# A change to a kernel

A Trainium2 kernel in raw Bass. Each change is traced through the code before it is run; then its result is given, and at the end why.

## The inputs

From the reference program:

~~~python
kernel_name = 'mk_macaron_d1_jaxref_r8_0dd04a'
~~~

The reference program's inputs, by name, type and shape:

~~~text
L0_attn_x: float32 [1, 2048, 128]
L0_attn_in_w: float32 [128, 512]
L0_attn_conv_w: float32 [256, 1, 4]
L0_attn_conv_b: float32 [256]
L0_attn_x_proj_w: float32 [256, 96]
L0_attn_dt_w: float32 [64, 256]
L0_attn_dt_b: float32 [256]
L0_attn_A_log: float32 [256, 16]
L0_attn_D: float32 [256]
L0_attn_out_w: float32 [256, 128]
L0_attn_norm_w: float32 [128]
L0_ffn_Wqkv: float32 [6, 128, 3072]
L0_ffn_q_scale: float32 [6, 64]
L0_ffn_k_scale: float32 [6, 64]
L0_ffn_Wo: float32 [6, 1024, 128]
L0_ffn_ln_g: float32 [6, 128]
L0_ffn_ln_b: float32 [6, 128]
L0_ffn_W1: float32 [6, 128, 682]
L0_ffn_b1: float32 [6, 682]
L0_ffn_W2: float32 [6, 341, 128]
L0_ffn_b2: float32 [6, 128]
~~~

## The kernel

This version passes the check below. Parts that the changes do not touch are left out, as marked.

~~~python
import numpy as np
import concourse.bass as bass
from concourse import mybir
from contextlib import ExitStack
F32 = mybir.dt.float32
F32R = mybir.dt.float32r
BF16 = mybir.dt.bfloat16
ALU = mybir.AluOpType
ACT = mybir.ActivationFunctionType
AX = mybir.AxisListType
L = 2048
D = 128
NT = 16
NL = 6
N = NT * NL
RAMP = 28
H = 16
UNITS = N // 4 + 1
CH = [(0, 128), (128, 128), (256, 85)]
EXP_LN = 6
TG = 8
P_G, P_B, P_B2, P_BA, P_BG = 0, 1, 2, 3, 6
NP = 9
M_NW, M_CB, M_D, M_CW, M_AL = 0, 1, 3, 5, 13
NM = 45
def build(nc, xT, consts, wqk, wvo, w1, w2, lpar, qks, mpar, in_w, xp_w, dt_w, out_w, out):
    ctx = ExitStack()
    with ctx:
        def sb(name, shape, dt=F32):
            return ctx.enter_context(nc.sbuf_tensor(name, shape, dt))
        def sem(name):
            return ctx.enter_context(nc.semaphore("s_" + name))
# ... lines 33 to 39 stand in the diff
        MP = sb("MP", [128, NM])
        TAB = sb("TAB", [128, TG, 4, 64])
        SS = sb("SS", [128, 2, 32])
        SL = sb("SL", [128, 2, 32])
        RN = sb("RN", [128, 2, 32])
        MX = sb("MX", [128, 2, 16])
        SM = sb("SM", [128, 2, 16])
        RI = sb("RI", [128, 2, 16])
        WH, WL = sb("WH", [128, 4096], F32R), sb("WL", [128, 4096], F32R)
        XH, XL = sb("XH", [128, 1536], F32R), sb("XL", [128, 1536], F32R)
        W1H, W1L = sb("W1H", [128, 682], F32R), sb("W1L", [128, 682], F32R)
        XNH, XNL = sb("XNH", [128, 512], F32R), sb("XNL", [128, 512], F32R)
        ARENA = sb("ARENA", [128, 33762])
        VT1 = sb("VT1", [128, 2048])
        MD = nc.dram_tensor("MD", (NL, 128, 2048), F32, kind="Internal").ap()
        EB = sb("EB", [128, 3])
        eps, lnb, eps2 = EB[:, 0:1], EB[:, 1:2], EB[:, 2:3]
        PS = ctx.enter_context(nc.psum_tensor("PS", [128, 4, 1024], F32))
        PSB = PS[:, :, :].rearrange("p s (h n) -> p (s h) n", h=2)
        top = [0]
        def take(n):
            top[0] += n
            assert top[0] <= 33762, top[0]
            return ARENA[:, top[0] - n:top[0]]
        def heads(ap, n=H):
            return ap.rearrange("p (h d) -> p h d", h=n)
        def bc(ap, n):
            return ap.unsqueeze(2).broadcast_to([128, ap.shape[1], n])
        def by_pairs(ap):
            return ap.rearrange("p (h t) -> p h t", h=8)
        def by_halves(ap):
            return ap.rearrange("p (s j k) -> p s j k", s=2, j=H)
        def tables(act):
            return act.add_instruction(mybir.InstLoadActFuncSet(
                name=nc.get_next_instruction_name(), act_func_set_id=EXP_LN, ins=[], outs=[]))
        A, B = take(L + 1), take(L + 1)
        WS, MS = take(2048), take(2048)
        W1 = take(682)
        W2 = [take(384) for _ in range(2)]
        pad = take(790)
        SQ = take(1024)
        QN, KN, QT = ([take(1024) for _ in range(2)] for _ in range(3))
        VT = (take(2048), VT1)
        T2 = take(1024)
        KT = [take(1280) for _ in range(2)]
        SB, P = (take(1024) for _ in range(2))
        OT4 = take(512)
        PTS = take(1024)
        HG = take(1536)
        V4 = [take(1536) for _ in range(2)]
        V3 = [take(512), take(512), pad[:, 0:512]]
        QKR = take(1280)
        VO0 = ARENA[:, 28354:30402]
        SX, RS, XC = HG[:, 0:512], HG[:, 512:1024], HG[:, 1024:1536]
        SXI, RSI = (SQ[:, 0:512], SQ[:, 512:1024], SQ[:, 0:512], SX), (T2[:, 0:512], T2[:, 512:1024], T2[:, 0:512], RS)
        top[0] = 0
        DB = [take(1024).rearrange("p (b t) -> p b t", b=2) for _ in range(2)]
        PR = [take(1024).rearrange("p (b t) -> p b t", b=2) for _ in range(2)]
        top[0] = 0
        hb = take(L)
        top[0] = 2 * (L + 1)
        MRS, MRH, HB = (take(L) for _ in range(3))
        XPW = take(192)
        assert top[0] <= 2 * (L + 1) + 6336
        top[0] = 2 * (L + 1) + 6336
        UC, RES, DL, DU = (take(2 * L).rearrange("p (c b t) -> p c b t", c=4, b=2) for _ in range(4))
        Y = DU
        ST = [take(1024).rearrange("p (b t) -> p b t", b=2) for _ in range(3)]
        BC = [take(1024) for _ in range(3)]
        CS = take(32)
        MW = take(256 + 256 + 256)
        DTW, OTW, DG = MW[0:65, 0:256], MW[:, 256:512], MW[:, 512:768]
        top[0] = 28354
        INW, SQX = take(512), take(1536)
        top[0] = 15554
        XCM = take(L)
        HR, SEL = WH[:, 0:L], WL[:, 0:32]
        NA = MP[:, M_AL:M_AL + 32]
        PSF = PS[:, :, :].rearrange("p s n -> p (s n)")
        SXT, RST, XCT = SQ[:, 0:512], SQ[:, 512:1024], T2[:, 0:512]
        def unit_tiles(u):
            return range(4 * u, 4 * u + 4) if u < UNITS - 2 else range(2 * u + N - 2 * UNITS, 2 * u + N - 2 * UNITS + 2)
        def unit(u):
            if u < UNITS - 2:
                return 512 * (u % 4), 512, slice(0, 512)
            o = 256 * (u - UNITS + 2)
            return 1536 + o, 256, slice(o, o + 256)
        const0_in, tab_in, const_in, out_put = (sem(n) for n in ("const0_in", "tab_in", "const_in", "out_put"))
        x_in = [sem(f"x_in{c}") for c in range(4)]
        ws_in = [sem(f"ws_in{g}") for g in range(2)]
        vo_in, mv_done, mv_ev, mv_put, mv_in, qk_in = (sem(n) for n in (
            "vo_in", "mv_done", "mv_ev", "mv_put", "mv_in", "qk_in"))
# ... lines 132 to 139 stand in the diff
        w_hi, w_lo = ([sem(f"{n}{g}") for g in ("q", "k", "va", "vb")] for n in ("w_hi", "w_lo"))
        q_done, k_done, va_done, vb_done = sem("q_done"), sem("k_done"), sem("va_done"), sem("vb_done")
        q_sq, k_sq, q_rot, k_rot, q_add, k_add, q_ss, k_ss = (sem(a + b) for b in (
            "_sq", "_rot", "_add", "_ss") for a in "qk")
        ss_max, ss_ln, rn_done, q_nrm, k_nrm, va_ev, vb_ev = (sem(n) for n in (
            "ss_max", "ss_ln", "rn_done", "q_nrm", "k_nrm", "va_ev", "vb_ev"))
        qT_done, kT_done, PT_done = (sem(n + "_done") for n in ("qT", "kT", "PT"))
        qT_ev, kT_ev, PT_ev, o_ev = (sem(n + "_ev") for n in ("qT", "kT", "PT", "o"))
        car_done, car_ev = sem("car_done"), sem("car_ev")
        S_done, mx_done, sub_done, exp_done, sm_done, ri_done = (sem(n + "_done") for n in (
            "S", "mx", "sub", "exp", "sm", "ri"))
        p_nrm, pv_done, oT_done, res_done = (sem(n) for n in ("p_nrm", "pv_done", "oT_done", "res_done"))
        f_mu, f_sq, f_var, f_ln, f_rs, f_xm, f_hi, f_lo, f_y, f_done = (
            sem("f_" + n) for n in ("mu", "sq", "var", "ln", "rs", "xm", "hi", "lo", "y", "done"))
        b_mul, b_add = sem("b_mul"), sem("b_add")
        f_hg, f_gelu, f_h = ([sem(f"f_{n}{j}") for j in range(3)] for n in ("hg", "gelu", "h"))
        w2_half, b2_half, x_half = sem("w2_half"), sem("b2_half"), sem("x_half")
        m_sel, m_na, m_neg, m_one = (sem("m_" + n) for n in ("sel", "na", "neg", "one"))
        m_mu, m_xc, m_sq, m_var, m_lnh, m_lnr, m_rh, m_rs, m_hb, m_xn, m_xs = (sem("m_" + n) for n in (
            "mu", "xc", "sq", "var", "lnh", "lnr", "rh", "rs", "hb", "xn", "xs"))
        m_u, m_g, m_c0, m_cv, m_uc, m_re, m_xp, m_xd, m_xh, m_xl = (sem("m_" + n) for n in (
            "u", "g", "c0", "cv", "uc", "re", "xp", "xd", "xh", "xl"))
        m_dt, m_min, m_ex, m_sp, m_dl, m_du, m_dw = (sem("m_" + n) for n in (
            "dt", "min", "ex", "sp", "dl", "du", "dw"))
        m_bc, m_bev, m_cs, m_pr, m_dg, m_y, m_yd, m_out, m_done = (sem("m_" + n) for n in (
            "bc", "bev", "cs", "pr", "dg", "y", "yd", "out", "done"))
        m_da, m_db, m_sc = ([sem(f"m_{n}{b}") for b in range(2)] for n in ("da", "db", "sc"))
        def mean_in(pe, r, c):
            if r == 0:
                pe.wait_ge(x_in[c], 16)
            else:
                pe.wait_ge(m_done, c + 1)
                if c < 2:
                    pe.wait_ge(m_bev, 63 + c)
                elif c == 2:
                    pe.wait_ge(m_sc[0], 64)
                    pe.wait_ge(m_sc[1], 64)
            nc.tensor.matmul(PS[:, c, 0:512], centre, X[:, 512 * c:512 * c + 512], start=True, stop=True).then_inc(i_mu, 1)
        def var_in(pe, r, c):
            pe.wait_ge(i_sq, 4 * r + c + 1)
            nc.tensor.matmul(PS[:, c, 512:1024], onesd, SXI[c], start=True, stop=True).then_inc(i_var, 1)
        def tensor_stack(pe, r):
            n0, c0, l0 = N * r, UNITS * r, NL * r
            def after_tile(eng, sem, n):
                if n >= 0:
                    eng.wait_ge(sem, n0 + min(n, N - 1) + 1)
            def after_chunk(eng, sem, c):
                if c >= 0:
                    eng.wait_ge(sem, c0 + min(c, N // 4 - 1) + 1)
            def project(n, g, slot, done):
                x = slice(128 * (n % 12), 128 * (n % 12) + 128)
# ... lines 191 to 311 left out
            def carry(n):
                if not 0 <= n < N or n % TG:
                    return
                prev = by_pairs(KT[(n - 1) % 2])
                if n == 0:
                    pe.wait_ge(pad_set, r + 1)
# ... lines 318 to 333 left out
            def score_masks(n, slot=3):
                for win in range(4):
                    pick = 32 * (n % NT == 0 and win == 0)
                    for par in range(2):
                        a, b = 64 * par, 64 * par + 64
                        nc.tensor.matmul(
                            PS[32 * win:32 * win + 32, slot, 512 * par:512 * par + 512], MK[a:b, pick:pick + 32],
                            MK[a:b, 64:128].unsqueeze(1).broadcast_to([64, 8, 64]), start=True, stop=False,
                            skip_group_check=True)
            def scores(n):
# ... lines 344 to 348 left out
                if n == 0:
                    pe.wait_ge(i_done, 4 * r + 4)
                    if r == 0:
                        pe.wait_ge(masks_set, 1)
# ... lines 353 to 399 left out
            def centre_product(u, bank):
                q0, w, o = unit(u)
                nc.tensor.matmul(PSB[:, bank, 0:w], centre, B[:, q0:q0 + w], start=True, stop=True).then_inc(f_mu, 1)
# ... lines 403 to 490 left out
            def finish_tiles():
                def tile(sem, n):
                    pe.wait_ge(sem, n0 + n + 1)
                def units(sem, u):
                    pe.wait_ge(sem, c0 + u + 1)
# ... lines 496 to 747 left out
        def scalar_stack(act, r):
# ... lines 749 to 839 left out
                if n == 1:
                    act.wait_ge(k_ss, n0 + 1)
                elif n:
                    act.wait_ge(q_ss, n0 + n + 1)
                act.activation(SQ if n > 1 else SB, PS[:, 0 if n > 1 else 1, :], ACT.Square).then_inc(k_sq, 1)
            def inverse_norms(n):
                if not 0 <= n < N:
                    return
                act.wait_ge(ss_max, n0 + n + 1)
                act.activation(SL[:, n % 2, :], SS[:, n % 2, :], ACT.Ln, scale=65536.0).then_inc(ss_ln, 1)
                if n >= 2:
                    act.wait_ge(q_nrm, n0 + n - 1)
                    act.wait_ge(k_nrm, n0 + n - 1)
                act.wait_ge(ss_ln, n0 + n + 1)
                act.activation(RN[:, n % 2, :], SL[:, n % 2, :], ACT.Exp, scale=-0.5, bias=lnb).then_inc(rn_done, 1)
            def v_evacuate_low(n, slot=2):
                if not 0 <= n < N:
                    return
                act.wait_ge(va_done, n0 + n + 1)
                if n >= 2:
                    act.wait_ge(v_in[n % 2], 256 * ((n0 + n) // 2))
                act.activation(VT[n % 2][:, 0:1024], PS[:, slot, :], ACT.Copy).then_inc(va_ev, 1)
                if n == 0:
                    v_evacuate_high(0, 1)
            def v_evacuate_high(n, slot=3):
                if not 0 <= n < N or n == 0 and slot == 3:
                    return
                act.wait_ge(vb_done, n0 + n + 1)
                if n >= 2:
                    act.wait_ge(v_in[n % 2], 256 * ((n0 + n) // 2))
                act.activation(VT[n % 2][:, 1024:2048], PS[:, slot, :], ACT.Copy).then_inc(vb_ev, 1)
            def q_evacuate(n, slot=2):
                if not 0 <= n < N:
                    return
                act.wait_ge(qT_done, n0 + n + 1)
                if n >= 2:
                    act.wait_ge(S_done, n0 + n - 1)
                act.activation(QT[n % 2], PS[:, slot, :], ACT.Copy).then_inc(qT_ev, 1)
            def k_evacuate(n, slot=1):
                if not 0 <= n < N:
                    return
                act.wait_ge(kT_done, n0 + n + 1)
                if n >= 2:
                    act.wait_ge(S_done, n0 + n - 1)
                if n >= 1:
                    act.wait_ge(car_ev, n0 + n)
                act.activation(by_pairs(KT[n % 2])[:, :, 32:160], by_pairs(PS[:, slot, :]), ACT.Copy).then_inc(kT_ev, 1)
            def carry_evacuate(n):
                if not 0 <= n < N:
                    return
                dst, prev = by_pairs(KT[n % 2])[:, :, 0:32], by_pairs(KT[(n - 1) % 2])[:, :, 128:160]
# ... lines 891 to 896 stand in the diff
                    act.wait_ge(kT_ev, n0 + n)
                    act.activation(dst, prev, ACT.Copy).then_inc(car_ev, 1)
            def exponentials(n):
                if not 0 <= n < N:
                    return
                act.wait_ge(sub_done, n0 + n + 1)
                if n >= 1:
                    act.wait_ge(PT_done, n0 + n)
                else:
                    act.wait_ge(q_add, n0 + 2)
                act.activation(by_halves(P), SB.rearrange("p (j s k) -> p s j k", j=H, s=2), ACT.Exp,
                               scale=8.0).then_inc(exp_done, 1)
            def p_evacuate(n, slot=2):
                if not 0 <= n < N:
                    return
                act.wait_ge(PT_done, n0 + n + 1)
                if n >= 1:
                    act.wait_ge(pv_done, n0 + n)
                act.activation(PTS, PS[:, slot, :], ACT.Copy).then_inc(PT_ev, 1)
            def o_evacuate(n, bank=2):
                if not 0 <= n < N:
                    return
                act.wait_ge(pv_done, n0 + n + 1)
                if n >= 4:
                    act.wait_ge(oT_done, c0 + n // 4)
                act.activation(OT4[:, 128 * (n % 4):128 * (n % 4) + 128], PSB[:, bank, 0:128], ACT.Copy).then_inc(o_ev, 1)
            def square(u, bank):
                q0, w, x = unit(u)
                act.wait_ge(f_mu, c0 + u + 1)
                if u >= UNITS - 2:
                    act.wait_ge(k_ss, n0 + N)
                elif u:
                    act.wait_ge(f_y, c0 + u)
                sq = SX if u < UNITS - 2 else SXT[:, x]
                act.activation(sq, PSB[:, bank, 0:w], ACT.Square).then_inc(f_sq, 1)
            def ffn_square(x):
                if 0 <= x < N and x % 4 == 3:
                    square(x // 4, 3)
            def inverse_root(u, bank):
                q0, w, x = unit(u)
                rs = RS if u < UNITS - 2 else RST[:, x]
                act.wait_ge(f_var, c0 + u + 1)
                act.activation(rs, PSB[:, bank, 0:w], ACT.Ln, bias=eps).then_inc(f_ln, 1)
                act.wait_ge(f_ln, c0 + u + 1)
                act.activation(rs, rs, ACT.Exp, scale=-0.5).then_inc(f_rs, 1)
            def ffn_rsqrt(x):
                if 0 <= x < N and x % 4 == 3:
                    inverse_root(x // 4, 2)
            def high_part(u):
                q0, w, x = unit(u)
                xc = XC if u < UNITS - 2 else XCT[:, x]
# ... lines 948 to 983 left out
            if r == 0:
                act.wait_ge(eps_set, 1)
# ... lines 986 to 1155 left out
        def layer_tables(l, g):
            scale = QKR[:, (l - 1) * 256:l * 256] if l else QKS[:, :]
            nc.vector.tensor_tensor(
                TAB[:, g, :, :], tab0[:, 256 * g:256 * g + 256].rearrange("p (a b) -> p a b", a=4),
                scale.rearrange("p (a b) -> p a b", a=4), ALU.mult).then_inc(tab_set, 1)
        def vector_stack(dve, r):
# ... lines 1162 to 1183 left out
            def table(n, j):
                return TAB[:, n % TG, j, :].rearrange("p (s d) -> p s d", s=2).unsqueeze(1).broadcast_to([128, H, 2, 32])
            def q_rotate1(n):
# ... lines 1187 to 1189 left out
                dve.wait_ge(tab_set, TG * (l0 + n // NT) + n % TG + 1)
# ... lines 1191 to 1209 left out
            def k_rotate2(n):
# ... lines 1211 to 1218 left out
                if n % NT >= NT - TG and n // NT + 1 < NL:
                    dve.wait_ge(k_rot, n0 + n + 1)
                    dve.wait_ge(qk_in, 16 * (r + 1))
                    layer_tables(n // NT + 1, n % TG)
# ... lines 1223 to 1263 left out
            def unit_residual(u, bank):
                q0, w, x = unit(u)
                dve.wait_ge(oT_done, c0 + u + 1)
                nc.vector.tensor_tensor(B[0:64, q0:q0 + w], PSB[0:64, bank, 0:w], A[0:64, q0:q0 + w], ALU.add)
                nc.vector.tensor_tensor(B[64:128, q0 + 1:q0 + w + 1], PSB[64:128, bank, 0:w], A[64:128, q0 + 1:q0 + w + 1],
# ... lines 1269 to 1281 left out
            def half_input(u):
# ... lines 1283 to 1285 left out
                nc.vector.scalar_tensor_tensor(X[0:64, q0:q0 + w], B[0:64, q0:q0 + w], 0.5, X[0:64, q0:q0 + w],
                                               ALU.mult, ALU.add)
                nc.vector.scalar_tensor_tensor(X[64:128, q0:q0 + w], B[64:128, q0 + 1:q0 + w + 1], 0.5,
# ... lines 1289 to 1297 left out
                par, h = LP[:, l * NP:(l + 1) * NP], HG[0:fn, 512 * j + x.start:512 * j + x.stop]
                dve.wait_ge(f_gelu[j], c0 + u + 1)
                nc.vector.scalar_tensor_tensor(h, PSF[0:fn, 512 * bank:512 * bank + w], par[0:fn, P_BA + j:P_BA + j + 1], h,
                                               ALU.add, ALU.mult).then_inc(f_h[j], 1)
            def gate0(x):
                if 0 <= x < N and x % 4 == 3:
                    gate(x // 4, 0, 2 * 2)
            def gate1(x):
                if 0 <= x < N and x % 4 == 3:
                    gate(x // 4, 1, 2 * 3)
            def gate2(x):
                if 0 <= x < N and x % 4 == 3:
                    gate(x // 4, 2, 2 * 1)
            def low_part(u):
                q0, w, x = unit(u)
                dve.wait_ge(f_hi, c0 + u + 1)
                nc.vector.tensor_tensor(XNL[:, x], XCT[:, x], XNH[:, x].bitcast(F32), ALU.subtract).then_inc(f_lo, 1)
            def half_output(u, bank):
                q0, w, x = unit(u)
                b2 = LP[:, (NL - 1) * NP + P_B2:(NL - 1) * NP + P_B2 + 1]
                dve.wait_ge(f_y, c0 + u + 1)
                dve.wait_ge(b2_half, 1)
                dve.wait_ge(x_half, 5 * r + u - 4 * (NL - 1) + 1)
                if u >= UNITS - 2:
                    nc.vector.tensor_scalar(X[:, q0:q0 + w], PSB[:, bank, 0:w], b2, None, ALU.add, ALU.bypass).then_inc(f_done, 1)
                    return
                nc.vector.scalar_tensor_tensor(X[0:64, q0:q0 + w], PSB[0:64, bank, 0:w], b2[0:64, :],
                                               X[0:64, q0:q0 + w], ALU.add, ALU.add)
                nc.vector.scalar_tensor_tensor(X[64:128, q0:q0 + w], PSB[64:128, bank, 0:w], b2[64:128, :],
                                               X[64:128, q0:q0 + w], ALU.add, ALU.add).then_inc(f_done, 1)
            def ffn_residual(x):
                if not 0 <= x < N or x % 4 != 3:
                    return
                c = x // 4
                l, q0 = c // 4, 512 * (c % 4)
                if l == NL - 1:
                    half_output(c, 3)
                    return
                par = LP[:, l * NP:(l + 1) * NP]
                dve.wait_ge(f_y, c0 + c + 1)
                nc.vector.scalar_tensor_tensor(A[0:64, q0:q0 + 512], PSB[0:64, 3, :], par[0:64, P_B2:P_B2 + 1],
                                               B[0:64, q0:q0 + 512], ALU.add, ALU.add)
                nc.vector.scalar_tensor_tensor(A[64:128, q0 + 1:q0 + 513], PSB[64:128, 3, :],
                                               par[64:128, P_B2:P_B2 + 1], B[64:128, q0 + 1:q0 + 513],
                                               ALU.add, ALU.add).then_inc(f_done, 1)
                if c % 4 == 3:
                    w1_low(l + 1)
                    if l + 1 == NL - 1:
                        dve.wait_ge(w2_in[1], 16 * (3 * r + 3))
                        nc.vector.tensor_scalar(W2[1], W2[1], 0.5, None, ALU.mult, ALU.bypass).then_inc(w2_half, 1)
            nc.vector.memset(A[64:128, 0:1], 0.0)
# ... lines 1349 to 1362 stand in the diff
                    dve.wait_ge(mv_done, t + 1)
                    nc.vector.tensor_copy(MS[:, 1024 * t:1024 * t + 1024], PS[:, 3, :]).then_inc(mv_ev, 1)
            for s in range(114):
                if s == 18 + 2:
                    scale_in(3)
                    if r == 0:
# ... lines 1369 to 1374 stand in the diff
                k_rotate2(s - 19)
                k_sums(s - 19)
                row_sums(s - 21)
                floor_sums(s - 19)
                gate0(s - 24)
                gate1(s - 24)
                gate2(s - 24)
                q_rotate1(s - 18)
                q_rotate2(s - 18)
                q_sums(s - 18)
                fold_bias(s - 20)
                ffn_residual(s - 24)
                row_max(s - 20)
                ffn_normalise(s - 23)
                subtract_max(s - 20)
                k_rotate1(s - 18)
            u = UNITS - 3
            k_rotate2(95)
            k_sums(95)
            floor_sums(95)
            residual(91)
            row_sums(93)
            row_max(94)
            subtract_max(94)
            normalise(u, 3)
            half_input(u)
            row_sums(94)
            row_max(95, 0)
            subtract_max(95, 0)
            row_sums(95)
            gate(u, 1, 0)
            gate(u, 2, 2)
            gate(u, 0, 4)
            unit_residual(u + 1, 7)
            half_input(u + 1)
            half_output(u, 3)
            normalise(u + 1, 4)
            low_part(u + 1)
            if r == 0:
                keep_centred(dve, 0, 1)
                keep_centred(dve, 1, 3)
            unit_residual(u + 2, 7)
            half_input(u + 2)
            normalise(u + 2, 4)
            low_part(u + 2)
            if r == 0:
                keep_centred(dve, 2, 5)
            gate(u + 1, 0, 0)
            gate(u + 1, 1, 1)
            gate(u + 1, 2, 3)
            gate(u + 2, 0, 6)
            gate(u + 2, 1, 7)
            gate(u + 2, 2, 2)
            half_output(u + 1, 5)
            half_output(u + 2, 4)
        def keep_centred(dve, c, bank):
            dve.wait_ge(m_mu, c + 1)
            if c == 3:
                dve.wait_ge(m_sq, 4)
            nc.vector.tensor_copy(XCM[:, 512 * c:512 * c + 512], PSB[:, bank, :]).then_inc(m_xc, 1)
        def vector_mamba(dve):
            chunks = [slice(512 * c, 512 * c + 512) for c in range(4)]
            def scaled(c):
                dve.wait_ge(m_rh, 1 + (c == 3))
                dve.wait_ge(m_xc, c + 1)
                nc.vector.scalar_tensor_tensor(hb[:, chunks[c]], XCM[:, chunks[c]], MP[:, M_NW:M_NW + 1], MRH[:, chunks[c]],
                                               ALU.mult, ALU.mult).then_inc(m_hb, 1)
            def taps(c):
                for k in range(3):
                    for b in (1, 0):
                        i = 6 * c + 2 * k + 1 - b
                        if k:
                            dve.wait_ge(m_cv, i - 1)
                        else:
                            dve.wait_ge(m_c0, 2 * c + 2 - b)
                        e = 3 - k if c == 0 else 0
                        t0 = 2048 * b + 512 * c + k - 3
                        nc.vector.scalar_tensor_tensor(
                            UC[:, c, b, e:512], PSF[:, t0 + e:t0 + 512], MP[:, M_CW + 4 * b + k:M_CW + 4 * b + k + 1],
                            UC[:, c, b, e:512], ALU.mult, ALU.add).then_inc(m_cv, 1)
            for c in range(3):
                scaled(c)
            keep_centred(dve, 3, 3)
            taps(0)
            scaled(3)
            for c in range(1, 4):
                taps(c)
            def keep_ranks(c):
                dve.wait_ge(m_xp, c + 1)
                nc.vector.tensor_copy(HB[0:64, chunks[c]], PSB[0:64, 4 + c, :]).then_inc(m_xd, 1)
            def low_ranks(c):
                dve.wait_ge(m_xh, c + 1)
                nc.vector.tensor_tensor(HR[96:128, chunks[c]], PSB[64:96, 4 + c, :], HR[64:96, chunks[c]].bitcast(F32),
                                        ALU.subtract).then_inc(m_xl, 1)
            def bounded(c):
                dve.wait_ge(m_dt, c + 1)
                nc.vector.tensor_scalar(DL[:, c, :, :], PSB[:, 2 * c:2 * c + 2, :], 20.0, None,
                                        ALU.min, ALU.bypass).then_inc(m_min, 1)
            def step(c):
                dve.wait_ge(m_sp, c + 1)
                nc.vector.tensor_tensor(DL[:, c, :, :], PSB[:, 2 * c:2 * c + 2, :], DL[:, c, :, :], ALU.max).then_inc(m_dl, 1)
            def input_step(c):
# ... lines 1477 to 1483 stand in the diff
            for b in range(2):
                last = nc.vector.tensor_scalar(DG[:, 128 * b:128 * b + 128], ident, MP[:, M_D + b:M_D + b + 1], None,
                                               ALU.mult, ALU.bypass)
            last.then_inc(m_dg, 1)
            low_ranks(0)
            keep_ranks(1)
            low_ranks(1)
            keep_ranks(2)
            bounded(0)
            low_ranks(2)
            keep_ranks(3)
            bounded(1)
            low_ranks(3)
            bounded(2)
            step(0)
            bounded(3)
            for c in range(1, 4):
                step(c)
            input_step(2)
            input_step(3)
            def drive(k):
                if k:
                    dve.wait_ge(m_bc, k + 1)
                else:
                    dve.wait_ge(m_bev, 1)
                if k in (0, 16):
                    dve.wait_ge(m_du, k // 16 + 1)
                elif k in (32, 48):
                    dve.wait_ge(m_dw, k // 16 - 1)
                if k >= 2:
                    dve.wait_ge(m_sc[0], k - 1)
                if k % 4 == 3:
                    dve.wait_ge(m_sc[1], k - 1)
                    nc.vector.tensor_tensor(DB[k % 2], DU[:, k // 16, :, :],
                                            PSB[:, 2 * (k % 2):2 * (k % 2) + 1, :].broadcast_to([128, 2, 512]),
                                            ALU.mult).then_inc(m_db[0], 1)
                else:
                    nc.vector.tensor_tensor(DB[k % 2][:, 0, :], DU[:, k // 16, 0, :], PSB[:, 2 * (k % 2), :],
                                            ALU.mult).then_inc(m_db[0], 1)
            def scan(k, b):
                h, n = k // 16, k % 16
                dve.wait_ge(m_da[b], k + 1)
                if b == 0 or k % 4 == 3:
                    dve.wait_ge(m_db[0], k + 1)
                else:
                    dve.wait_ge(m_db[1], k + 1 - (k + 1) // 4)
                if b == 0 and k >= 3:
                    dve.wait_ge(m_pr, k - 2)
                    if k < 51:
                        dve.wait_ge(m_cs, k - 2)
# ... lines 1534 to 1561 left out
        def pool_stack(pool, r):
# ... lines 1563 to 1625 left out
            if r == 0:
                nc.gpsimd.memset(V3[2], 0.0)
                nc.gpsimd.memset(KT[1], 0.0).then_inc(pad_set, 1)
# ... lines 1629 to 1631 left out
            if r == 1:
# ... lines 1633 to 1635 left out
                nc.gpsimd.memset(KT[1], 0.0).then_inc(pad_set, 1)
# ... lines 1637 to 1693 left out
                    pool.wait_ge(m_dw, k // 16 - 1)
                if k >= 2:
                    pool.wait_ge(m_sc[1], k - 1)
                nc.gpsimd.tensor_tensor(DB[k % 2][:, 1, :], DU[:, k // 16, 1, :], BC[k % 3][:, 0:512], ALU.mult).then_inc(m_db[1], 1)
            def read_out(k):
                pool.wait_ge(m_sc[0], k + 1)
                pool.wait_ge(m_sc[1], k + 1)
                if k >= 2:
                    pool.wait_ge(m_y, k - 1)
                c = BC[k % 3][:, 512:1024].unsqueeze(1).broadcast_to([128, 2, 512])
                nc.gpsimd.tensor_tensor(PR[k % 2], ST[k % 3], c, ALU.mult).then_inc(m_pr, 1)
            drive(0)
            for k in range(64):
                if k < 63:
                    drive(k + 1)
                read_out(k)
        def sync_stack(sp, r):
            n0, c0, l0 = N * r, UNITS * r, NL * r
            def load_projection(l):
                for g in range(2):
                    s = slice(1024 * g, 1024 * g + 1024)
                    sp.dma_start(WS[:, s], wqk[l, :, s]).then_inc(ws_in[g], 16)
            def load_down(l):
                sp.dma_start(W2[l % 2], w2[l]).then_inc(w2_in[l % 2], 16)
            def load_up(l):
                sp.dma_start(W1, w1[l]).then_inc(w1_in, 16)
            def put_merged(l):
                sp.wait_ge(mv_ev, 2 * l + 2)
                sp.dma_start(MD[l], MS).then_inc(mv_put, 16)
            def load_merged(l):
                sp.dma_start(MS, MD[l]).then_inc(mv_in, 16)
            def spread(n, a):
                p, c = slice(32 * a, 32 * a + 32), slice(512 * a, 512 * a + 512)
                for j in range(4):
                    dst = V4[n % 2][p, 512 * j:512 * j + 512] if j < 3 else V3[n % 3][p, :]
                    sp.dma_start(dst, VT[n % 2][32 * j:32 * j + 32, c]).then_inc(v_in[n % 2], 16)
            def spread_values(n):
                if n == 0 and r == 0:
                    sp.wait_ge(mv_done, 2)
                if n >= 2:
                    sp.wait_ge(pv_done, n0 + n - 1)
                sp.wait_ge(vb_ev, n0 + n + 1)
                for a in (2, 3):
                    spread(n, a)
                sp.wait_ge(va_ev, n0 + n + 1)
                for a in (0, 1):
                    spread(n, a)
            if r == 1:
                load_projection(0)
                sp.wait_ge(mv_put, 16 * NL)
# ... lines 1744 to 1753 stand in the diff
            for l in range(2):
                load_down(l)
            if r == 1:
                sp.wait_ge(m_out, 4)
            sp.dma_start(QKR, qks[:, 256:NL * 256]).then_inc(qk_in, 16)
            for n in range(N):
                spread_values(n)
                l, T = divmod(n, NT)
                if r == 0 and n == 0:
                    put_merged(0)
                if l + 1 < NL and T == 2:
                    for g in range(2):
                        sp.wait_ge(w_lo[g], l0 + l + 1)
                    if r == 0:
                        sp.dma_start(WS, wvo[l + 1]).then_inc(vo_in, 16)
                    else:
                        load_projection(l + 1)
                        for g in range(2, 4):
                            sp.wait_ge(w_lo[g], l0 + l + 1)
                        load_merged(l + 1)
                if l + 1 < NL and T == 10 and r == 0:
                    sp.wait_ge(mv_done, 2 * l + 4)
                    load_projection(l + 1)
                    put_merged(l + 1)
                if l + 1 < NL and T == 12:
                    sp.wait_ge(w1_lo, l0 + l + 1)
                    if r == 0:
                        sp.wait_ge(b_add, l + 1)
                    load_up(l + 1)
                if 1 <= l < NL - 1 and T == 13:
                    sp.wait_ge(f_y, c0 + 4 * l)
                    load_down(l + 1)
        block = ctx.enter_context(nc.Block())
        @block.sync
        def _(sp):
            sp.dma_start(C[:, 0:512], consts[:, 0:512]).then_inc(const0_in, 16)
            for c in range(4):
                sp.dma_start(X[:, 512 * c:512 * c + 512], xT[:, 512 * c:512 * c + 512]).then_inc(x_in[c], 16)
            sync_stack(sp, 0)
            sp.wait_ge(pv_done, N - 1)
            sp.dma_start(INW, in_w).then_inc(inw_in, 16)
            sp.wait_ge(f_done, UNITS)
            for a, b in ((XPW, xp_w), (DTW, dt_w), (OTW, out_w)):
                sp.dma_start(a, b).then_inc(mw_in, 16)
            sp.wait_ge(m_g, 8)
            sp.wait_ge(m_xs, 4)
            sp.wait_ge(m_hb, 4)
            sp.wait_ge(m_dt, 4)
            sync_stack(sp, 1)
            for u, a, b in ((UNITS - 3, 0, 1536), (UNITS - 2, 1536, 1792), (UNITS - 1, 1792, 2048)):
# ... lines 1804 to 1806 left out
        @block.scalar
        def _(act):
            scalar_stack(act, 0)
            act.wait_ge(f_done, UNITS)
            scalar_mamba(act)
            scalar_stack(act, 1)
        @block.tensor
        def _(pe):
            tensor_stack(pe, 0)
            pe.wait_ge(f_done, UNITS)
            tensor_mamba(pe)
            tensor_stack(pe, 1)
        @block.vector
        def _(dve):
            vector_stack(dve, 0)
            dve.wait_ge(f_done, UNITS)
            vector_mamba(dve)
            vector_stack(dve, 1)
        @block.gpsimd
        def _(pool):
            nc.gpsimd.memset(eps, 1e-5)
            nc.gpsimd.memset(eps2, 1e-10)
            nc.gpsimd.memset(lnb, float(8 * np.log(2.0))).then_inc(eps_set, 1)
            pool_stack(pool, 0)
            pool.wait_ge(f_done, UNITS)
            pool_mamba(pool)
            pool_stack(pool, 1)
def shape_constants():
    half = np.arange(0, 64, 2, dtype=np.float32)
    inv = (np.float32(1.0) / np.float32(10000.0) ** (half / np.float32(64))).astype(np.float64)
    base = ((half + 0.4 * 64) / (1.4 * 64)).astype(np.float64)
    two = lambda a, b: np.concatenate([a, b], 1)
    tabs = []
    for g in range(TG):
        pos = 128 * g + np.arange(128, dtype=np.float64)[:, None]
        ang, decay = pos * inv, base ** ((pos - 64 * TG) / 16)
        cos, sin = np.cos(ang), np.sin(ang)
        tabs += [two(cos, cos) * two(decay, decay), two(-sin, sin) * two(decay, decay),
                 two(cos, cos) / two(decay, decay), two(-sin, sin) / two(decay, decay)]
    m = np.zeros((128, 128))
    c, s, g = np.cos(128 * TG * inv), np.sin(128 * TG * inv), base ** (4 * TG)
    for o in (0, 64):
        for d in range(32):
            a, b = o + d, o + 32 + d
            m[a, a] = m[b, b] = c[d] * g[d]
            m[b, a] = s[d] * g[d]
            m[a, b] = -s[d] * g[d]
    i, j = np.arange(32)[:, None], np.arange(64)[None, :]
    ok = (i <= j) & (j <= i + 32)
    pick = np.zeros((64, 64))
    pick[np.arange(64), np.arange(64)] = 1
# ... lines 1858 to 1864 stand in the diff
    a = {k: np.asarray(v) for k, v in inputs.items()}
    f = {k[len("L0_ffn_"):]: v for k, v in a.items() if k.startswith("L0_ffn_")}
    m = {k[len("L0_attn_"):]: v for k, v in a.items() if k.startswith("L0_attn_")}
    consts = shape_constants()
    wq = f["Wqkv"]
    wqk = wq[:, :, :2048]
    wv = wq[:, :, 2048:].reshape(NL, 128, 8, 2, 64).transpose(0, 3, 2, 4, 1)
    wo = f["Wo"].reshape(NL, 8, 2, 64, 128).transpose(0, 2, 1, 3, 4)
    wvo = np.stack([w.reshape(NL, 4, 2, 2, 64, 128).transpose(0, 3, 4, 2, 1, 5) for w in (wv, wo)], 3).reshape(NL, 128, 2048)
    w2 = np.zeros((NL, 384, 128), wq.dtype)
    w2[:, :341] = f["W2"]
    w2 = w2.reshape(NL, 3, 128, 128).transpose(0, 2, 1, 3).reshape(NL, 128, 384)
    lpar = np.zeros((128, NL, NP), wq.dtype)
    lpar[:, :, P_G], lpar[:, :, P_B], lpar[:, :, P_B2] = f["ln_g"].T, f["ln_b"].T, f["b2"].T
    for j, (f0, fn) in enumerate(CH):
        lpar[:fn, :, P_BA + j] = f["b1"][:, f0:f0 + fn].T
        lpar[:fn, :, P_BG + j] = f["b1"][:, 341 + f0:341 + f0 + fn].T
    swap = np.r_[32:64, 0:32]
    qs, ks = f["q_scale"], f["k_scale"]
    qks = np.stack([qs, qs[:, swap], ks, ks[:, swap]], 1).reshape(1, NL * 256)
    qks = np.ascontiguousarray(np.broadcast_to(qks, (128, NL * 256)))
    mpar = np.zeros((128, NM), wq.dtype)
    mpar[:, M_NW] = m["norm_w"]
    for b in range(2):
        s = slice(128 * b, 128 * b + 128)
        mpar[:, M_CB + b], mpar[:, M_D + b] = m["conv_b"][s], m["D"][s]
        mpar[:, M_CW + 4 * b:M_CW + 4 * b + 4] = m["conv_w"][s, 0]
        mpar[:, M_AL + 16 * b:M_AL + 16 * b + 16] = m["A_log"][s]
    def halves(w):
        return w.reshape(2, 128, -1).transpose(1, 0, 2).reshape(128, -1)
    arrays = {
        "xT": m["x"][0].T, "consts": consts, "wqk": wqk, "wvo": wvo, "w1": f["W1"], "w2": w2,
        "lpar": lpar.reshape(128, NL * NP), "qks": qks, "mpar": mpar, "in_w": m["in_w"],
        "xp_w": halves(m["x_proj_w"]), "dt_w": np.concatenate([m["dt_w"], m["dt_b"][None]], 0), "out_w": halves(m["out_w"]),
    }
    nc = _bacc.Bacc("TRN2", target_bir_lowering=False, num_devices=1, dynamic_dma_scratch_size=1024)
    args = []
    for k in list(arrays):
        v = np.ascontiguousarray(arrays.pop(k))
        arrays[f"in_{k}"] = v
        args.append(nc.dram_tensor(f"in_{k}", v.shape, mybir.dt.from_np(v.dtype), kind="ExternalInput").ap())
    args.append(nc.dram_tensor("out_0", (128, L), F32, kind="ExternalOutput").ap())
    build(nc, *args)
    r = _run(nc, [arrays], core_ids=[0])
    return np.ascontiguousarray(r.results[0]["out_0"].T).reshape(1, L, D)
~~~

## The check

Each version is built for the chip and then run in the instruction-level simulator with its race detector on. The run must end, and the outputs must be finite and agree with the reference within bounds. A version can fail by a data race, a semaphore race, a deadlock, NaN or inf, wrong values, a read of memory that it has not written, or a refusal by the build. The simulator fills memory that was never written with NaN and refuses most reads of bytes that still belong to an earlier tile.

## Change 1, to the kernel above

~~~diff
--- before.py
+++ after.py
@@ -33,7 +33,7 @@
         X = sb("X", [128, L])
         C = sb("C", [128, 512 + 2048 + 128 + 1])
         ident, onesd, centre, conv_m = (C[:, 128 * i:128 * i + 128] for i in range(4))
-        tab0, fall = C[:, 512:2560], C[:, 2688:2689]
+        tab0, fall = C[:, 640:2688], C[:, 2688:2689]
         MK = sb("MK", [128, 128], BF16)
         LP = sb("LP", [128, NL * NP])
         QKS = sb("QKS", [128, 256])
@@ -132,8 +132,8 @@
         w2_in = [sem(f"w2_in{i}") for i in range(2)]
         w1_in, inw_in, mw_in = sem("w1_in"), sem("inw_in"), sem("mw_in")
         v_in = [sem(f"v_in{i}") for i in range(2)]
-        eps_set, pad_set, masks_set, edge_set, tab_set = (sem(n) for n in (
-            "eps_set", "pad_set", "masks_set", "edge_set", "tab_set"))
+        eps_set, pad_set, masks_set, late_in, tab_set = (sem(n) for n in (
+            "eps_set", "pad_set", "masks_set", "late_in", "tab_set"))
         i_mu, i_sq, i_var, i_ln, i_rs, i_done = (sem("i_" + n) for n in (
             "mu", "sq", "var", "ln", "rs", "done"))
         x_hi, x_lo, w1_hi, w1_lo = (sem(n) for n in ("x_hi", "x_lo", "w1_hi", "w1_lo"))
@@ -891,6 +891,8 @@
                 if n >= 2:
                     act.wait_ge(S_done, n0 + n - 1)
                 if n % TG == 0:
+                    if r == 0 and n == 0:
+                        act.wait_ge(late_in, 16)
                     act.wait_ge(car_done, (n0 + n) // TG + 1)
                     act.activation(dst, by_pairs(PSB[:, 2 if n else 5, 0:256]), ACT.Copy, scale=fall).then_inc(car_ev, 1)
                 else:
@@ -1349,14 +1351,14 @@
             if r == 0:
                 dve.wait_ge(const0_in, 16)
                 dve.wait_ge(tab_in, 32)
-                nc.vector.tensor_copy(MK[:, :], C[:, 2560:2688]).then_inc(masks_set, 1)
-                for g in range(TG):
+                nc.vector.tensor_copy(MK[:, :], C[:, 512:640]).then_inc(masks_set, 1)
+                for g in range(4):
                     layer_tables(0, g)
             scale_in(0)
             scale_in(1)
             if r == 1:
                 gate_out(dve, 3)
-            nc.vector.memset(B[64:128, 0:1], 0.0).then_inc(edge_set, 1)
+            nc.vector.memset(B[64:128, 0:1], 0.0)
             scale_in(2)
             if r == 0:
                 for t in range(2):
@@ -1369,6 +1371,11 @@
                         dve.wait_ge(const_in, 32)
                         b2 = LP[:, (NL - 1) * NP + P_B2:(NL - 1) * NP + P_B2 + 1]
                         nc.vector.tensor_scalar(b2, b2, 0.5, None, ALU.mult, ALU.bypass).then_inc(b2_half, 1)
+                if s == 18 + 3:
+                    if r == 0:
+                        dve.wait_ge(late_in, 16)
+                    for g in range(4, TG):
+                        layer_tables(0, g)
                 if s == 18 + 4:
                     w1_low(0)
                 residual(s - 23)
@@ -1477,7 +1484,7 @@
                 dve.wait_ge(m_dl, 4)
                 nc.vector.tensor_tensor(DU[:, c, :, :], DL[:, c, :, :], UC[:, c, :, :], ALU.mult).then_inc(m_dw, 1)
             keep_ranks(0)
-            for g in range(TG):
+            for g in range(4):
                 layer_tables(0, g)
             dve.wait_ge(m_na, 1)
             nc.vector.tensor_scalar(NA, NA, -1.0, None, ALU.mult, ALU.bypass).then_inc(m_neg, 1)
@@ -1744,10 +1751,11 @@
                 load_merged(0)
             else:
                 sp.dma_start(WS[:, 0:1024], wqk[0, :, 0:1024]).then_inc(ws_in[0], 16)
-                sp.dma_start(C[:, 512:2689], consts[:, 512:2689]).then_inc(tab_in, 16)
+                sp.dma_start(C[:, 512:1664], consts[:, 512:1664]).then_inc(tab_in, 16)
                 sp.dma_start(QKS[:, :], qks[:, 0:256]).then_inc(tab_in, 16)
                 sp.dma_start(WS[:, 1024:2048], wqk[0, :, 1024:2048]).then_inc(ws_in[1], 16)
                 sp.dma_start(VO0, wvo[0]).then_inc(vo_in, 16)
+                sp.dma_start(C[:, 1664:2689], consts[:, 1664:2689]).then_inc(late_in, 16)
                 for a, b in ((LP[:, :], lpar), (MP[:, :], mpar)):
                     sp.dma_start(a, b).then_inc(const_in, 16)
             load_up(0)
@@ -1858,7 +1866,7 @@
     mask = np.where(np.concatenate([ok, ok & (j >= 32)], 0), 0, -1e30)
     masks = [np.concatenate([x, x], 0) for x in (pick, mask)]
     eye, mean = np.eye(128), np.full((128, 128), 1 / 128)
-    return np.concatenate([eye, mean, eye - mean, m] + tabs + masks + [np.tile(base, 4)[:, None] ** (4 * TG)], 1).astype(np.float32)
+    return np.concatenate([eye, mean, eye - mean, m] + masks + tabs + [np.tile(base, 4)[:, None] ** (4 * TG)], 1).astype(np.float32)
 def kernel(**inputs):
     import concourse.bacc as _bacc
     from concourse.bass_utils import run_bass_kernel_spmd as _run
~~~

### Trace

1. The hunks, in order.
 - `tab0` moves from `C[:, 512:2560]` to `C[:, 640:2688]`; `fall` stays at column 2688.
 - Semaphore `edge_set` is replaced by `late_in`; the count of names stays five.
 - `carry_evacuate` (Scalar) gains `act.wait_ge(late_in, 16)` for r = 0, n = 0.
 - The Vector prologue copies `MK` from `C[:, 512:640]`, builds tables g = 0..3 only, and the memset of `B[64:128, 0:1]` loses its increment.
 - At s = 21 the Vector queue waits for `late_in` (r = 0) and builds g = 4..7, in both rounds.
 - `vector_mamba` builds g = 0..3 only.
 - Sync splits the load: `C[:, 512:1664]` on `tab_in`, and `C[:, 1664:2689]` on `late_in`.
 - `shape_constants` puts masks ahead of the tables.

2. Column layout. `eye, mean, eye - mean, m` fill 0:512. `masks` is two pieces, `pick` and `mask`, each 64 wide and stacked to 128 rows, so 512:640. `tabs` holds 8 groups of four [128, 64] pieces, 256 columns each, so 640:2688. The last column is 2688. The total is 2689, equal to the width of `C`. Within `MK`, columns 0:64 are the pick and 64:128 the mask, as `MK[a:b, pick:pick + 32]` and `MK[a:b, 64:128]` expect; both pieces moved together, so this is unchanged. Host order and chip slices agree.

3. Does the first DMA cover the first readers? `layer_tables(0, g)` reads `tab0[:, 256 * g:256 * g + 256]`, that is columns 640+256g to 896+256g. For g = 0 this is 640:896; for g = 3 it is 1408:1664. The load ends at exactly 1664. The `MK` source 512:640 is inside it. Both follow `dve.wait_ge(tab_in, 32)`, and `tab_in` receives two increments of 16, from `C` and `QKS`. The Trainium skill's DMA page says that shared increments are ambiguous at intermediate values; 32 is the full total of the only two DMAs, so both have landed.

4. The late half: g = 4 reads 1664:1920 and g = 7 reads 2432:2688. All lie in `C[:, 1664:2689]`. The read at s = 21 in r = 0 is preceded by `dve.wait_ge(late_in, 16)`. Only one DMA increments `late_in`, and it sits in the branch taken when r is not 1, so it is issued once. In r = 1 the Vector queue has already passed that wait, and no printed line rewrites `C`. No overlap exists between the late write 1664:2689 and the earlier reads up to 1664.

5. Is `fall` (column 2688) read too early? It used to arrive under `tab_in`, which is awaited on Vector. Its printed reader is `ACT.Copy, scale=fall` on Scalar, under `n % TG == 0`. The first such call is r = 0, n = 0, and the new wait stands before that activation. Calls for n = 8, 16 and onwards, and all of r = 1, come later on the same queue after a wait for full completion. That is a direct order for Scalar, with no dependence on Vector.

6. Table counts, r = 0. The prologue brings `tab_set` to 4. `q_rotate1(n)` waits `TG * (l0 + n // NT) + n % TG + 1`. The loop calls it with s - 18: n = 0 at s = 18 needs 1, n = 3 at s = 21 needs 4. The new block precedes all calls of s = 21 and raises the count to 8. n = 4 at s = 22 needs 5. n = 7 needs 8, and n = 8 needs 1. Since `tab_set` increments come from Vector in order, count 5 does mean that g = 4 is complete.

7. Could a later layer's table be written before the late ones? `k_rotate2(8)` runs at s = 27 and writes `layer_tables(1, 0)`, count 9. `k_rotate2(15)` at s = 34 writes (1, 7), count 16. Tile 16 at s = 34 needs 9; its `q_rotate1` comes after `k_rotate2` in the body. Tile 23 needs 16. The block at s = 21 is before all of these. By the end of r = 0 the count is 8 + 5·8 = 48.

8. Round 1, where `l0` = 6. Mamba adds four, giving 52. Tile 0 needs 49, tile 3 needs 52. At s = 21, four more give 56; tile 4 needs 53 at s = 22. Layer 1 continues with 57 at tile 8. The numbering matches the old one.

9. Are slots `TAB[:, 4..7]` still in use when rewritten in r = 1? Their last reader in r = 0 is tile 95 (95 % 8 = 7), finished by `k_rotate2(95)` before the tail, and the whole mamba stretch lies between. The new write happens later than the old one did. In r = 1 tiles 0..3 use slots 0..3 only. The scale operand is `QKS` for l = 0, which stands in its own tensor outside `ARENA`, so neither `QKR` nor mamba buffers touch it.

10. Is `edge_set` missed by a waiter? No printed line waits on it; many lines are left out, and a leftover use would be a Python name error. In substance, the memset is followed on Vector by many incrementing instructions. A reader such as `centre_product`, which reads `B[:, q0:q0 + w]` with column 0 at u = 0, comes after the Vector residual for that unit, issued from s = 26 or so. The neighbour `memset(A[64:128, 0:1], 0.0)` is published in the same manner. The exact wait of the PE reader is not shown.

11. Can the new waits hang? Sync issues `ws_in[0]`, `C`, `QKS`, `ws_in[1]`, `VO0`, then the late DMA, with no wait shown between them in this branch. Before it only plain loads of `C` and `X` stand. `late_in` therefore reaches 16 without help from Scalar or Vector. Nothing circular arises. In r = 1 neither engine waits for it again.

12. Operand legality. The late DMA moves 1025 fp32 columns over 128 partitions, dim 0 being the partitions. The other edits are the same instructions with new offsets, all multiples of 4 bytes. SBUF growth is nil, and semaphore count is unchanged.

13. `const_in` still receives 32 from `LP` and `MP`, now issued after the late load. Its printed Vector wait at s = 20 is `wait_ge(const_in, 32)`, unaffected by the order. Other readers of `LP` and `MP` are partly in omitted lines, but none could have relied on `tab_in`, which was issued before them.

14. Weighing. No printed line leads to a failure. The riskiest new accesses are `scale=fall` on Scalar, closed by `act.wait_ge(late_in, 16)`, and the g = 4..7 reads at s = 21, closed by `dve.wait_ge(late_in, 16)` with the tables ready one step before tile 4. The residual risk is an unseen use of `edge_set` or of the old `C` columns. The forecast is a pass.

Verdict before the run: it passes the check (chance of passing: 92 in 100).

### Result

The version passed the check. It also gave the right result on a Trainium2 chip.

## Why change 1 passed

A near version failed with a data race:

~~~text
RaceCondition: Single-core race (core 0)
READ(C) without proper synchronization with prior op WRITE(C) that updates s_late_in to 16, but this READ only waited on s_late_in >= 0. The prior op is SDMA packets on HWDGE queue of SP (qSPDynamicHW) engines 0,1,2,3,4,5,6,7,8,9,10,11,12,13,14,15 (#10 on engine 0).
Prior Instruction I-62 :  SP DMACopy out=[dt.float32@C_set+1664:[[2689, 128], [1, 1025]]] in=[dt.float32@in_consts_set+1664:[[2689, 128], [1, 1025]]] queue=qSPDynamicHW mode=Copy oob_is_err=True cce_op=AluOpType.bypass single_packet=False ant_dge_precooked=True  update:S[s_late_in]+=16
[cut]
~~~

From that version to this one:

~~~diff
--- before.py
+++ after.py
@@ -892,4 +892,6 @@
                     act.wait_ge(S_done, n0 + n - 1)
                 if n % TG == 0:
+                    if r == 0 and n == 0:
+                        act.wait_ge(late_in, 16)
                     act.wait_ge(car_done, (n0 + n) // TG + 1)
                     act.activation(dst, by_pairs(PSB[:, 2 if n else 5, 0:256]), ACT.Copy, scale=fall).then_inc(car_ev, 1)
~~~

The split most easily breaks at `fall`, column 2688 of `C`. It now lands with `C[:, 1664:2689]` on `late_in`, and its first printed reader is the Scalar copy with `scale=fall` in `carry_evacuate(0)`. The added `act.wait_ge(late_in, 16)` stands before that activation. One DMA increments `late_in`, so 16 is its full count. The DMA page says that only the full increment shows all data landed, which is the rule that decides the case.

The near version differs only by lacking this wait. Its message names `WRITE(C)` over 1664 to 2688 and a `READ(C)` that waited on `s_late_in >= 0`. The message is cut before the reader, which is likely this Scalar activation: `car_done` reports PE work and does not show that the late DMA landed. Before the change `fall` came with `tab_in`, awaited on Vector; the path from there to Scalar likely ran through later semaphores, partly in omitted lines.

The other late readers, tables 4 to 7, follow `dve.wait_ge(late_in, 16)` on Vector. Tables 0 to 3 end at column 1664, where the first DMA ends. The table count reaches 8 at s = 21, before tile 4 needs 5 at s = 22.

The trace in hindsight. Step 5 decided it: it found `fall` among the late columns and closed it with the Scalar wait whose absence raced in the near version. One detail is false. Step 9 says "finished by `k_rotate2(95)` before the tail", but the loop ends at s = 113 with `k_rotate2(94)`; `k_rotate2(95)` is in the tail, still before mamba, so the conclusion stands. The recounted columns and `tab_set` values (4, 8, 48, 52, 56) hold. Step 10 rested on omitted waits for `B`, and step 13 on omitted readers of `LP` and `MP`. The build and the clean run settle the doubt about a leftover `edge_set` name, and the simulator raised no race on `B`; the chip run showed a right result.

To carry over. When one DMA load is split across two semaphores, list every reader of the later part, small scalar operands on other engines included, and check that each is ordered after that part has landed, for instance by a wait for the new semaphore's full count.
